# A change to a kernel

A Trainium2 kernel in raw Bass. Each change is traced through the code before it is run; then its result is given, and at the end why.

## The inputs

The reference program's inputs, by name, type and shape:

~~~text
x: float32 [1250, 512]
src: int32 [41250]
dst: int32 [41250]
edge_attr_512: float32 [41250, 512]
L0_gnn_virt_h: float32 [1, 512]
L0_gnn_virt_edge_index: int32 [2, 1]
L0_gnn_Wq: float32 [512, 512]
L0_gnn_Wk: float32 [512, 512]
L0_gnn_Wv: float32 [512, 512]
L0_gnn_bn_gamma: float32 [512]
L0_gnn_bn_beta: float32 [512]
L0_mix_w_qkv: float32 [512, 1536]
L0_mix_w_out: float32 [512, 512]
L0_mix_b_out: float32 [512]
L0_ffn_gate_w: float32 [8, 512]
L0_ffn_w1: float32 [8, 512, 128]
L0_ffn_b1: float32 [8, 128]
L0_ffn_w2: float32 [8, 128, 512]
L0_ffn_b2: float32 [8, 512]
L0_ffn_sw1: float32 [512, 512]
L0_ffn_sb1: float32 [512]
L0_ffn_sw2: float32 [512, 512]
L0_ffn_sb2: float32 [512]
L1_gnn_Wm: float32 [512, 512]
L1_gnn_bm: float32 [512]
L1_gnn_Wu: float32 [512, 1024]
L1_gnn_bu: float32 [512]
L1_gnn_gamma: float32 [512]
L1_gnn_beta: float32 [512]
L1_mix_qkv_w: float32 [1536, 512]
L1_mix_qkv_b: float32 [1536]
L1_mix_out_w: float32 [512, 512]
L1_mix_out_b: float32 [512]
L1_mix_ln_gamma: float32 [512]
L1_mix_ln_beta: float32 [512]
L1_ffn_attn_w: float32 [512, 1]
L1_ffn_attn_b: float32 [1]
L1_ffn_gate_w: float32 [512, 8]
L1_ffn_gate_b: float32 [8]
L1_ffn_w1: float32 [8, 512, 256]
L1_ffn_b1: float32 [8, 256]
L1_ffn_w2: float32 [8, 256, 512]
L1_ffn_b2: float32 [8, 512]
~~~

## The kernel

This version passes the check below. Parts that the changes do not touch are left out, as marked.

~~~python
import concourse.bass as bass
from concourse import mybir
from contextlib import ExitStack
import numpy as np
F32 = mybir.dt.float32
F32R = mybir.dt.float32r
BF16 = mybir.dt.bfloat16
FP16 = mybir.dt.float16
I32 = mybir.dt.int32
U32 = mybir.dt.uint32
U16 = mybir.dt.uint16
ALU = mybir.AluOpType
ACT = mybir.ActivationFunctionType
AX = mybir.AxisListType
ds = bass.ds
N = 1250
D = 512
# ... lines 18 to 20 left out
P = 125
NT = N // P
# ... lines 23 to 30 left out
EPS = 1e-5
class Kernel:
    def __init__(self, nc, ctx):
        self.nc, self.ctx = nc, ctx
        self.banks = ctx.enter_context(nc.psum_tensor("banks", [128, 8, 512], F32))
        self.sems = []
    def sem(self, name):
        self.sems.append(self.nc.alloc_semaphore(name=name))
        return self.sems[-1]
    def clear(self):
        self.nc.clear_and_free_semaphores(self.sems)
        self.nc.all_engine_barrier()
# ... lines 43 to 49 stand in the diff
        def sb(name, shape, dt):
            return ctx.enter_context(nc.sbuf_tensor(name, shape, dt))
# ... lines 52 to 67 left out
        oh_s = sb("oh_s", [128, GC, 3 * SW], BF16)
        oh_d = sb("oh_d", [128, GC, P + 1], F32R)
# ... lines 70 to 75 stand in the diff
        s_all = k.sem("s_all")
        s_tab = k.sem("s_tab")
# ... lines 78 to 80 left out
        s_oh = [k.sem(f"s_oh{c}") for c in range(GC)]
        s_use = [k.sem(f"s_use{c}") for c in range(GC)]
# ... lines 83 to 88 stand in the diff
        banks = k.banks
        block = ctx.enter_context(nc.Block())
        edge_h = edge_attr.rearrange("(c p) f -> c p f", p=EC)
        def visits(eng, t):
            v0 = eng.value_load(tab[0:1, 0, ds(t, 1)], min_val=0, max_val=NT * G)
            v1 = eng.value_load(tab[0:1, 1, ds(t, 1)], min_val=1, max_val=NT * G)
            return v0, v1
        @block.sync
        def _(sp):
            sp.dma_start(idx_i[:, 0, :], src).then_inc(s_idx, 16)
# ... lines 99 to 104 stand in the diff
                    g = sp.snap(nc.s_assert_within(v + shift - NT * G, 0, G - 1))
                    for c in range(GC):
# ... lines 107 to 112 stand in the diff
                      allow_small_or_imprecise_dtypes=True)
            pool.iota(iota_t[:, :, :], [[P, NT], [1, P + 1]], base=0, channel_multiplier=0,
                      allow_small_or_imprecise_dtypes=True)
            pool.iota(tcol[:, 0, :, :], [[P, NT], [0, G]], base=0, channel_multiplier=0,
                      allow_small_or_imprecise_dtypes=True)
            pool.iota(tcol[:, 1, :, :], [[P, NT], [0, G]], base=P, channel_multiplier=0,
                      allow_small_or_imprecise_dtypes=True)
            pool.iota(gnum[:, 0, :, :], [[0, NT], [1, G]], base=1, channel_multiplier=0,
                      allow_small_or_imprecise_dtypes=True)
            pool.iota(gnum[:, 1, :, :], [[0, NT], [-1, G]], base=G, channel_multiplier=0,
# ... lines 123 to 130 left out
            with pool.Fori(0, NT) as t:
                v0, v1 = visits(pool, t)
                with pool.Fori(v0, v1) as v:
                    for c in POOL_LO:
                        pool.wait_ge(s_hi[c], v + 1)
                        pool.wait_ge(s_use[c], v + 1)
                        pool.tensor_tensor(e_lo[:, c, :], raw[:, c, :], e_hi[:, c, :].bitcast(F32),
# ... lines 138 to 144 stand in the diff
            with act.Fori(0, NT) as t:
                v0, v1 = visits(act, t)
                with act.Fori(v0, v1) as v:
                    for c in range(GC):
                        act.wait_ge(s_raw[c], v * 16 + 16)
                        act.wait_ge(s_use[c], v + 1)
                        act.copy(e_hi[:, c, :], raw[:, c, :]).then_inc(s_hi[c], 1)
                act.wait_ge(s_fin, t + 1)
# ... lines 153 to 168 stand in the diff
            dve.tensor_reduce(gext[:, 0, :], dg, AX.X, ALU.max).then_inc(s_prep, 1)
            dve.tensor_reduce(gext[:, 1, :], dg, AX.X, ALU.min, negate=True).then_inc(s_prep, 1)
# ... lines 171 to 173 left out
            def link(ins):
                step[0] += 1
                ins.then_inc(s_prep, 1)
                dve.wait_ge(s_prep, step[0])
# ... lines 178 to 197 left out
            link(dve.tensor_scalar(tab[:, 2, :], lo, float(NT * G), None, ALU.add))
# ... lines 199 to 205 stand in the diff
                shift = dve.value_load(tab[0:1, 2, ds(t, 1)], min_val=0, max_val=2 * NT * G)
                with dve.Fori(v0, v1) as v:
                    g = dve.snap(nc.s_assert_within(v + shift - NT * G, 0, G - 1))
                    for c in range(GC):
                        chunk = ds(g * GC + c, 1)
                        dve.wait_ge(s_use[c], v + 1)
                        dve.tensor_scalar(oh_s[:, c, :], iota_s[:, :], src_f[:, chunk], None, ALU.is_equal)
                        tile_nodes = iota_t[:, ds(t, 1), :].rearrange("p a f -> p (a f)")
# ... lines 214 to 216 left out
                        if c not in POOL_LO:
# ... lines 218 to 227 stand in the diff
                pe.sem_inc(s_use[c], 1)
            pe.sem_inc(s_tr, 1)
            pe.wait_ge(s_tab, 1)
            with pe.Fori(0, NT) as t:
                v0, v1 = visits(pe, t)
                pe.wait_ge(s_ct, t + 1)
                pe.wait_ge(s_es, t + 1)
# ... lines 235 to 250 left out
                pe.matmul(banks[:P, 3, :], zero_b[:, 0:P], zero_b[:, :], start=False, stop=True).then_inc(s_fin, 1)
                pe.wait_ge(s_ct, t + 2)
                pe.wait_ge(s_tre, t + 1)
# ... lines 254 to 257 left out
class Weights:
    def __init__(self, k, sb, name, pieces, stages=2):
        self.pieces, self.stages = [], stages
        for dram, hi, lo in pieces:
            rows = min(max(1, STAGE // hi.shape[-1]), hi.shape[1])
            self.pieces += [((dram, r, rows), hi[:, r:r + rows], lo[:, r:r + rows])
                            for r in range(0, hi.shape[1], rows)] if len(hi.shape) == 3 else [((dram, 0, 0), hi, lo)]
        self.stage = sb(f"{name}_stage", [128, stages, STAGE], F32)
        self.s_in = [k.sem(f"s_{name}_w_in{b}") for b in range(stages)]
        self.s_hi = k.sem(f"s_{name}_w_hi")
        self.s_lo = k.sem(f"s_{name}_w_lo")
    def view(self, n):
        hi = self.pieces[n][1]
        rows, size = hi.shape[0], hi.free_size()
        flat = self.stage[:rows, n % self.stages, 0:size]
        return flat if len(hi.shape) == 2 else flat.rearrange("p (a b) -> p a b", b=hi.shape[-1])
    def load(self, sp, *chosen, first=0, last=None):
        for n, ((dram, r, rows), _, _) in list(enumerate(self.pieces))[first:last]:
# ... lines 276 to 282 left out
    def high(self, act):
        for n, (_, hi, _) in enumerate(self.pieces):
            act.wait_ge(self.s_in[n % self.stages], 16 * (n // self.stages + 1))
            act.copy(hi, self.view(n)).then_inc(self.s_hi, 1)
    def low(self, dve):
        for n, (_, hi, lo) in enumerate(self.pieces):
# ... lines 289 to 291 left out
        for n, (_, hi, lo) in enumerate(self.pieces):
# ... lines 293 to 296 left out
    def wait(self, pe, pieces=None):
# ... lines 298 to 306 left out
class Normed:
    def __init__(self, k, sb, name, x, mean, rstd, ident, bank, affine=None):
        self.k, self.x, self.mean, self.rstd, self.ident, self.bank = k, x, mean, rstd, ident, bank
        self.affine = affine
        self.xn = sb(f"{name}_xn", [P, 2, D], F32)
        self.hi = sb(f"{name}_hi", [128, KT, 2, P], F32R)
        self.lo = sb(f"{name}_lo", [128, KT, 2, P], F32R)
        self.s_xn = k.sem(f"s_{name}_xn")
        self.s_aff = k.sem(f"s_{name}_aff")
        self.s_xt = k.sem(f"s_{name}_xt")
        self.s_hi = k.sem(f"s_{name}_hi")
        self.s_lo = k.sem(f"s_{name}_lo")
        self.s_used = k.sem(f"s_{name}_used")
# ... lines 320 to 345 left out
    def high(self, act, i):
        for h in range(2):
            act.wait_ge(self.s_xt, 2 * i + h + 1)
            act.wait_ge(self.s_used, i + 1)
            act.copy(self.hi[:, :, h, :], self.psum(h)).then_inc(self.s_hi, 1)
# ... lines 351 to 362 left out
def chain(eng, sem, start=0):
    n = [start]
    def link(ins):
        n[0] += 1
# ... lines 367 to 411 stand in the diff
    with ExitStack() as ctx:
        def sb(name, shape, dt):
            return ctx.enter_context(nc.sbuf_tensor(name, shape, dt))
# ... lines 415 to 417 left out
        with ExitStack() as inner:
            def sbi(name, shape, dt):
                return inner.enter_context(nc.sbuf_tensor(name, shape, dt))
# ... lines 421 to 437 left out
            def _(sp):
                w.load(sp)
                late.load(sp)
            @block.gpsimd
            def _(pool):
                pool.memset(vs[:, :, :, DH:DH + 1], 1.0).then_inc(s_one, 1)
                late.split(pool)
# ... lines 445 to 481 left out
            def _(dve):
                dve.sem_inc(s_kl, 2)
                xt.rows(dve, 0)
                w.low(dve)
                xt.low(dve, 0)
                with dve.Fori(0, NP) as i:
                    xt.rows(dve, i + 1)
                    for a in range(4):
                        dve.wait_ge(s_kh, 4 * i + a + 1)
                        for e, (r0, r1) in enumerate(rows):
                            q0, q1 = rows[1 - e]
                            ins = dve.tensor_tensor(kst[q0:q1, 2 * a + e, kcols(i)], banks[r0:r1, 2 + a % 2, 0:2 * P],
                                                    kst[r0:r1, 2 * a + e, kcols(i)].bitcast(F32), ALU.subtract)
                        ins.then_inc(s_kl, 1)
                    xt.low(dve, i + 1)
# ... lines 497 to 507 left out
        on = sb("on", [P, 2, D // 2], F32)
# ... lines 509 to 522 left out
        block = ctx.enter_context(nc.Block())
        rows = ((0, 64), (64, 128))
# ... lines 525 to 591 left out
        def _(act):
# ... lines 593 to 598 left out
            def out(i, h):
# ... lines 600 to 602 left out
                act.copy(so[:, h % 2, :], banks[:DH + 1, 2 + h % 2, 0:2 * P]).then_inc(s_so, 1)
# ... lines 604 to 623 left out
        def _(dve):
# ... lines 625 to 634 left out
            def divide(i, q):
# ... lines 636 to 641 left out
                dve.reciprocal(zr[:, 1], zr[:, 0]).then_inc(s_n, 1)
# ... lines 643 to 687 left out
def batchnorm_phase(k, x, y, ones_n, gamma, beta):
    nc, banks = k.nc, k.banks
    with ExitStack() as ctx:
        def sb(name, shape, dt):
            return ctx.enter_context(nc.sbuf_tensor(name, shape, dt))
# ... lines 693 to 704 left out
        block = ctx.enter_context(nc.Block())
        def tile(a, t):
            return a[:, ds(t, 1), :].rearrange("p a f -> p (a f)")
        @block.sync
        def _(sp):
            sp.dma_start(row[:, 0, :], gamma.partition_broadcast(P)).then_inc(s_row, 16)
            sp.dma_start(row[:, 1, :], beta.partition_broadcast(P)).then_inc(s_row, 16)
        @block.tensor
        def _(pe):
            for t in range(NT):
                ins = pe.matmul(banks[:P, 0, :], ones_n[:P, :P], y[:, t, :], start=t == 0, stop=t == NT - 1)
            ins.then_inc(s_m, 1)
            pe.sem_inc(s_u, 2)
            for t in range(NT):
                pe.wait_ge(s_s, t + 1)
                pe.matmul(banks[:P, 1, :], ones_n[:P, :P], sq[:, t % 2, :], start=t == 0,
                          stop=t == NT - 1).then_inc(s_u, 1)
        @block.scalar
        def _(act):
            with act.Fori(0, NP) as i:
                for h in range(2):
                    act.wait_ge(s_d, 2 * i + h + 1)
                    act.wait_ge(s_u, 2 * i + h + 1)
                    act.activation(sq[:, h, :], tile(y, 2 * i + h), ACT.Square).then_inc(s_s, 1)
            act.wait_ge(s_c, 1)
            act.activation(inv[:, 1, :], inv[:, 0, :], ACT.Sqrt).then_inc(s_v, 1)
# ... lines 731 to 750 left out
        def _(pool):
            with pool.Fori(0, NP) as i:
                for h in range(2):
                    pool.wait_ge(s_o, 4 * i + 3 + h)
                    pool.tensor_tensor(tile(y, 2 * i + h), tile(y, 2 * i + h), tile(x, 2 * i + h),
                                       ALU.add).then_inc(s_p, 1)
def mix_phase(k, name, x, y, mean, rstd, ident, mask, head_cols, head_rows, wqkv, qkv_b, q_cols, wout, out_b, affine=None, base=None):
    nc, banks = k.nc, k.banks
    with ExitStack() as ctx:
        def sb(nm, shape, dt):
            return ctx.enter_context(nc.sbuf_tensor(f"{name}_{nm}", shape, dt))
        def sem(nm):
            return k.sem(f"s_{name}_{nm}")
# ... lines 764 to 768 left out
        rows = sb("rows", [P, 5, D], F32)
# ... lines 770 to 772 left out
        with ExitStack() as inner:
            def sbi(nm, shape, dt):
                return inner.enter_context(nc.sbuf_tensor(nm, shape, dt))
            wk = [sbi(f"{name}_wk{a}", [128, KT, D], F32R) for a in range(2)]
            wv = [sbi(f"{name}_wv{a}", [128, KT, D], F32R) for a in range(2)]
            wo = [sbi(f"{name}_wo{a}", [128, KT, D], F32R) for a in range(2)]
            wsrc = wqkv.rearrange("(c p) f -> p c f", p=128)
            w = Weights(k, sbi, f"{name}k", [
                (wsrc[:, :, D:2 * D], wk[0][:], wk[1][:]), (wsrc[:, :, 2 * D:3 * D], wv[0][:], wv[1][:])], stages=3)
            late = Weights(k, sbi, f"{name}l", [
                (wout.rearrange("(c p) f -> p c f", p=128), wo[0][:], wo[1][:]),
# ... lines 784 to 789 stand in the diff
            ones = sbi(f"{name}_ones", [P, 2], F32)
            kvm = sbi(f"{name}_kvm", [128, KT, 128], F32)
            ksm = sbi(f"{name}_ksm", [128, KT], F32)
            ks8f = sbi(f"{name}_ks8f", [128, KT, H], F32)
            hcol = sbi(f"{name}_hcol", [128, KT, H], F32)
            hrow = sbi(f"{name}_hrow", [H, KT, 128], F32)
            kvt = [sbi(f"{name}_kvt{a}", [128, KT, 128], F32R) for a in range(2)]
# ... lines 797 to 804 left out
            def _(sp):
                sp.dma_start(rows[:, 2, :], out_b.partition_broadcast(P)).then_inc(s_row, 16)
                sp.dma_start(hcol[:, :, :], head_cols).then_inc(s_row, 16)
                sp.dma_start(hrow[:, :, :], head_rows).then_inc(s_row, 16)
                if affine:
                    sp.dma_start(rows[:, 3, :], affine[0].partition_broadcast(P)).then_inc(s_row, 16)
                    sp.dma_start(rows[:, 4, :], affine[1].partition_broadcast(P)).then_inc(s_row, 16)
                if bias:
                    sp.dma_start(rows[:, 0, :], qkv_b[D:2 * D].partition_broadcast(P)).then_inc(s_row, 16)
                    sp.dma_start(rows[:, 1, :], qkv_b[2 * D:3 * D].partition_broadcast(P)).then_inc(s_row, 16)
                    sp.dma_start(bq[:, :], q_cols).then_inc(s_row, 16)
                w.load(sp)
                late.load(sp)
            nrow = 48 + (32 if affine else 0) + (48 if bias else 0)
            @block.gpsimd
            def _(pool):
                pool.memset(ones[:, :], 1.0).then_inc(s_one, 1)
                late.split(pool)
            @block.tensor
            def _(pe):
# ... lines 825 to 851 left out
                for j in range(KT):
# ... lines 853 to 855 left out
                    ins = product(pe, banks[:, 2 + j, :], kvt, wo, lambda a, b, c: (a[:, c, :], b[:, c, :]), [j])
# ... lines 857 to 862 stand in the diff
                    for h in range(2):
                        if bias:
                            act.wait_ge(s_kb, 2 * i + h + 1)
                            src = kf[:, h, :]
                        else:
                            act.wait_ge(s_kp, 2 * i + h + 1)
                            src = banks[:P, 2 + h, :]
                        act.activation(kx[:, h, 0, :], src, ACT.Exp)
                        act.activation(kx[:, h, 1, :], src, ACT.Relu).then_inc(s_ke, 1)
                    for h in range(2):
                        act.wait_ge(s_kf, 2 * i + h + 1)
                        act.copy(kh[:, h, :], kf[:, h, :]).then_inc(s_kh, 1)
                    for h in range(2):
# ... lines 876 to 879 left out
                        act.copy(vh[:, h, :], vf[:, h, :] if bias else banks[:P, 4 + h, :]).then_inc(s_vh, 1)
                    xt.high(act, i + 1)
                act.wait_ge(s_f, 3)
                act.copy(kvt[0][:, :, :], kvm[:, :, :]).then_inc(s_f, 1)
                for j in range(KT):
                    act.wait_ge(s_w, j + 1)
# ... lines 886 to 891 stand in the diff
                w.low(dve)
                xt.low(dve, 0)
                with dve.Fori(0, NP) as i:
# ... lines 895 to 955 left out
        block = ctx.enter_context(nc.Block())
        def tile(a, t):
            return a[:, ds(t, 1), :].rearrange("p a f -> p (a f)")
# ... lines 959 to 999 left out
        def _(act):
            def elu(i):
# ... lines 1002 to 1006 left out
                for f in range(KT):
                    act.wait_ge(s_qf, KT * i + f + 1)
                    act.copy(qp[0][:, f, :], qf[:, f, :]).then_inc(s_qh, 1)
# ... lines 1010 to 1012 left out
            with act.Fori(0, NP) as i:
                act.wait_ge(s_zr, i + 1)
                act.copy(zs[0][:, :], rz[:, 1, :]).then_inc(s_zh, 1)
                act.wait_ge(s_qz, i + 2)
                act.wait_ge(s_o, 2 * i + 1)
                act.copy(qs[0][:, :, :, :].rearrange("p c h n -> p c (h n)"), qz[:, :, :]).then_inc(s_sh, 1)
# ... lines 1019 to 1021 left out
        def _(dve):
# ... lines 1023 to 1043 left out
            with dve.Fori(0, NP) as i:
# ... lines 1045 to 1047 left out
                dve.reciprocal(rz[:, 1, :], rz[:, 0, :]).then_inc(s_zr, 1)
# ... lines 1049 to 1071 left out
        def _(pool):
            pool.sem_inc(s_y, 2)
            with pool.Fori(0, NP) as i:
                for h in range(2):
                    t = 2 * i + h
                    if once is not None:
                        pool.wait_ge(s_b, t + 1)
                    pool.wait_ge(s_t, t + 3)
                    pool.tensor_tensor(tile(y, t), tile(y, t), tmp[:, h, :], ALU.add).then_inc(s_y, 1)
def eps_of(name):
    return {"mix0": 1e-6, "mix1": 1e-8}[name]
def flat(a, t):
    return a[:, ds(t, 1), :].rearrange("p a f -> p (a f)")
def plain(a, b, c):
    return a[:, c, :], b[:, c, :]
def experts_phase(k, x, mean, rstd, ident, sel, gate_w, w1, sw1, w2, sw2, b1_cols, b2_rows):
    nc, banks = k.nc, k.banks
    EX, FT = 8, 12
    with ExitStack() as ctx:
        def sb(nm, shape, dt):
            return ctx.enter_context(nc.sbuf_tensor(f"moe_{nm}", shape, dt))
        def sem(nm):
            return k.sem(f"s_moe_{nm}")
# ... lines 1095 to 1105 left out
            (w1.rearrange("(c p) f -> p c f", p=128), v1[0][:], v1[1][:])])
        late = Weights(k, sb, "moel", [
# ... lines 1108 to 1113 stand in the diff
        iota8 = sb("iota8", [P, EX], F32)
        g1 = sb("g1", [P, 8, 2, EX], F32)
# ... lines 1116 to 1123 left out
        s_ct = sem("ct")
# ... lines 1125 to 1132 left out
        block = ctx.enter_context(nc.Block())
# ... lines 1134 to 1136 left out
        def _(sp):
            sp.dma_start(b1[:, :], b1_cols).then_inc(s_bl, 16)
            sp.dma_start(hp[0:EX, :, :].rearrange("p a b -> p (a b)"), sel[:, 0:4 * P]).then_inc(s_bl, 16)
            sp.dma_start(hr[0:EX, :, :].rearrange("p a b -> p (a b)"), sel[:, 4 * P:8 * P]).then_inc(s_bl, 16)
            sp.dma_start(g1[0:EX, 0:2, :, :].rearrange("p a b c -> p (a b c)")[:, 0:EX * 128 - 8 * P],
                         sel[:, 8 * P:EX * 128]).then_inc(s_bl, 16)
            w.load(sp)
            late.load(sp)
        @block.gpsimd
        def _(pool):
            pool.iota(iota8[:, :], [[1, EX]], base=0, channel_multiplier=0,
                      allow_small_or_imprecise_dtypes=True).then_inc(s_c0, 1)
            late.split(pool)
        @block.tensor
        def _(pe):
# ... lines 1152 to 1156 left out
            with pe.Fori(0, NP) as i:
# ... lines 1158 to 1163 left out
                for q, f in enumerate(order):
                    if q == 3:
# ... lines 1166 to 1169 left out
                        ins.then_inc(s_ct, 1)
# ... lines 1171 to 1184 left out
                for h in range(2):
# ... lines 1186 to 1191 left out
                        ins = product(pe, out, ht, v2, half_of(h), [f], first=False, last=q == FT - 1)
# ... lines 1193 to 1198 stand in the diff
            with act.Fori(0, NP) as i:
                act.wait_ge(s_gs, LINKS * i + 2)
                act.activation(g1[:, 1], g1[:, 0], ACT.Exp).then_inc(s_ge, 1)
                for q in range(FT + 1):
# ... lines 1203 to 1208 left out
                    if q:
# ... lines 1210 to 1214 left out
                        act.copy(ht[0][:, f, :, :].rearrange("p h n -> p (h n)"),
                                 (hp if f < EX else hr)[:, m % 2, :]).then_inc(s_hh, 1)
                xt.high(act, i + 1)
        @block.vector
# ... lines 1219 to 1224 stand in the diff
            dve.tensor_copy(flat_sel[:, 4 * P:8 * P], hr[0:EX, :, :].rearrange("p a b -> p (a b)")).then_inc(s_c0, 1)
# ... lines 1226 to 1233 left out
            with dve.Fori(0, NP) as i:
                xt.rows(dve, i + 1)
                n = [0]
                def link(ins):
                    n[0] += 1
                    ins.then_inc(s_gs, 1)
                    dve.wait_ge(s_gs, LINKS * i + n[0])
# ... lines 1241 to 1266 left out
                dve.wait_ge(s_ct, i + 1)
# ... lines 1268 to 1290 left out
def graph_phase(k, x, y, mean, rstd, ident, deg, counts_d, esum_d, wm, wu, bias_rows, gamma, beta):
    nc, banks = k.nc, k.banks
    with ExitStack() as ctx:
        def sb(nm, shape, dt):
            return ctx.enter_context(nc.sbuf_tensor(f"gn_{nm}", shape, dt))
        def sem(nm):
            return k.sem(f"s_gn_{nm}")
# ... lines 1298 to 1316 left out
        stats = sb("stats", [P, NT, nc.vector.BN_STATS_DIM], F32)
        mv = sb("mv", [P, NT, 2], F32)
# ... lines 1319 to 1324 left out
        s_ag = sem("ag")
# ... lines 1326 to 1335 left out
        s_ln, s_sq, s_f1, s_f2 = sem("ln"), sem("sq"), sem("f1"), sem("f2")
        block = ctx.enter_context(nc.Block())
# ... lines 1338 to 1340 left out
        def _(sp):
            def load(n):
                t = tile_of(sp, n)
                sp.wait_ge(s_cl, n + 1)
                sp.dma_start(cin[:, :, :], counts_d[ds(t, 1), :, :, :].rearrange("t p a d -> (t p) a d")).then_inc(s_in[0], 16)
                sp.wait_ge(s_e1, n + 1)
                sp.dma_start(ein[:, :], esum_d[ds(t, 1), :, :].rearrange("t p f -> (t p) f")).then_inc(s_in[1], 16)
# ... lines 1348 to 1360 left out
            for landed in s_in:
                sp.wait_ge(landed, (NT + 3) * 16)
        @block.gpsimd
        def _(pool):
            late.split(pool)
            pool.wait_ge(s_row, 32)
            with pool.Fori(0, NT) as t:
                pool.tensor_tensor(flat(y, t), flat(y, t), row[:, 1, :], ALU.add).then_inc(s_yb, 1)
        @block.tensor
        def _(pe):
            def sums(n, h):
# ... lines 1372 to 1377 left out
                ins.then_inc(s_ag, 1)
            pe.sem_inc(xt.s_used, 1)
            pe.sem_inc(s_ag, 1)
# ... lines 1381 to 1388 left out
            with pe.Fori(0, NP) as i:
                pe.wait_ge(s_ge, 2 * i + 1)
                for h in range(2):
# ... lines 1392 to 1396 left out
                    pe.transpose(banks[0:2, 6 + h, 0:P], ag[:, h, D:D + 2], ident[:P, :P]).then_inc(s_at, 1)
# ... lines 1398 to 1423 left out
        def _(act):
            def counts_high(n):
                act.wait_ge(s_in[0], n * 16 + 16)
                act.wait_ge(s_ag, n + 1)
                act.copy(cs[0][:, :, :], cin[:, :, :]).then_inc(s_ch, 1)
            act.sem_inc(s_ge, 1)
            for t in range(NT):
                act.wait_ge(s_xf, t + 1)
                act.copy(xa[0][:, t, :], xf[:, t % 2, :]).then_inc(s_xh, 1)
# ... lines 1433 to 1437 left out
            with act.Fori(0, NP) as i:
                act.wait_ge(s_mp, KT * i + 1)
                act.wait_ge(s_u, 2 * i + 1)
                for h in range(2):
                    act.wait_ge(s_at, 2 * i + h + 3)
                    act.copy(at[0][:, :, h, :], banks[:, 4 + h, 0:KT * P].rearrange("p (c n) -> p c n", n=P))
                    act.copy(gt[:, h, :], banks[0:2, 6 + h, 0:P]).then_inc(s_ah, 1)
                counts_high(2 * i + 3)
                for f in range(KT):
                    act.wait_ge(s_mp, KT * i + f + 2)
                    act.copy(mt[0][:, f, :, :].rearrange("p h n -> p (h n)"), banks[:, 6 + f % 2, 0:2 * P]).then_inc(s_mh, 1)
# ... lines 1449 to 1455 left out
            act.activation(lr[:, 1, :], lr[:, 0, :], ACT.Sqrt).then_inc(s_sq, 1)
        @block.vector
        def _(dve):
# ... lines 1459 to 1462 left out
            def average(n, h):
                t = tile_of(dve, n)
                dve.wait_ge(s_in[1], n * 16 + 16)
                dve.wait_ge(s_ag, n + 2)
# ... lines 1467 to 1470 left out
                dve.tensor_scalar(ag[:, h, 0:D], ag[:, h, 0:D], rd[:, 1, ds(t, 1)], None, ALU.mult).then_inc(s_e2, 1)
# ... lines 1472 to 1500 left out
            with dve.Fori(0, NP) as i:
# ... lines 1502 to 1520 left out
                for h in range(2):
# ... lines 1522 to 1524 left out
                    dve.tensor_tensor(flat(x, t), xf[:, h, :], og[:, h, :], ALU.add).then_inc(s_go, 1)
                xt.low(dve, i + 1)
                for h in range(2):
                    t = 2 * i + h
                    dve.wait_ge(s_go, t + 3)
                    dve.bn_stats(flat(stats, t), flat(x, t)).then_inc(s_bs, 1)
            dve.wait_ge(s_bs, NT)
            for t in range(NT):
                dve.bn_aggr(mv[:, t, :], stats[:, t, :]).then_inc(s_bs, 1)
            dve.wait_ge(s_bs, 2 * NT)
            dve.tensor_scalar(lr[:, 0, :], mv[:, :, 1], EPS, None, ALU.add).then_inc(s_ln, 1)
            dve.wait_ge(s_sq, 1)
            dve.reciprocal(lr[:, 2, :], lr[:, 1, :]).then_inc(s_ln, 1)
# ... lines 1538 to 1550 left out
def pooled_phase(k, x, mean, rstd, ident, attn_w, attn_b, gate_w, gate_b, w1, b1_cols, w2, b2):
    nc, banks = k.nc, k.banks
    EX, HT, TOP = 8, 2, 2
    with ExitStack() as ctx:
        def sb(nm, shape, dt):
            return ctx.enter_context(nc.sbuf_tensor(f"po_{nm}", shape, dt))
        def sem(nm):
            return k.sem(f"s_po_{nm}")
# ... lines 1559 to 1561 left out
        with ExitStack() as inner:
            def sbi(nm, shape, dt):
                return inner.enter_context(nc.sbuf_tensor(f"po_{nm}", shape, dt))
# ... lines 1565 to 1567 left out
            gb = sbi("gb", [1, EX], F32)
            xa = sbi("xa", [P, NT, D], F32)
            xw = sbi("xw", [P, 2, D], F32)
            sc = sbi("sc", [P, 2, NT], F32)
            top = sbi("top", [128, 2], F32)
            glob = sbi("glob", [128, 1], F32)
            tot = sbi("tot", [128, 1], F32)
            pl = sbi("pl", [128, KT], F32)
            r1 = sbi("r1", [1, 8, EX], F32)
# ... lines 1577 to 1582 stand in the diff
            @block.sync
            def _(sp):
                sp.dma_start(aw[:, :], attn_w.partition_broadcast(P)).then_inc(s_in, 16)
                sp.dma_start(ab[:, :], attn_b.partition_broadcast(P)).then_inc(s_in, 16)
                sp.dma_start(gw[:, :, :], gate_w.rearrange("(c p) e -> p c e", p=128)).then_inc(s_in, 16)
                sp.dma_start(gb[:, :], gate_b.partition_broadcast(1)).then_inc(s_in, 16)
            @block.gpsimd
            def _(pool):
                pool.memset(ones[:, :], 1.0)
                pool.iota(iota8[:, :], [[1, EX]], base=0, channel_multiplier=0,
                          allow_small_or_imprecise_dtypes=True).then_inc(s_c, 1)
                pool.wait_ge(s_s, 4)
# ... lines 1595 to 1600 stand in the diff
                        dve.tensor_scalar(xa[:, t, :], x[:, t, :], mean[:, t:t + 1], rstd[:, t:t + 1], ALU.subtract,
                                          ALU.mult).then_inc(s_x, 1)
                    if t >= 2:
                        dve.wait_ge(s_m, t - 1)
                        dve.tensor_reduce(sc[:, 0, t - 2:t - 1], xw[:, t % 2, :], AX.X, ALU.add).then_inc(s_w, 1)
                    if 1 <= t <= NT:
                        dve.wait_ge(s_x, t)
# ... lines 1608 to 1643 left out
                link(dve.reciprocal(r0[:, 7:8], r0[:, 6:7]))
                link(dve.tensor_scalar(gn[:, :], r0[:, 3:5], r0[:, 7:8], None, ALU.mult))
                dve.sem_inc(s_gb, 1)
                dve.wait_ge(s_gb, 2)
# ... lines 1648 to 1653 stand in the diff
                act.activation(r1[:, 2], r1[:, 1], ACT.Exp).then_inc(s_ge, 1)
            @block.tensor
# ... lines 1656 to 1701 left out
        block = ctx.enter_context(nc.Block())
        @block.sync
        def _(sp):
            e = [sp.value_load(chosen[0:1, j:j + 1], min_val=0, max_val=EX - 1) for j in range(TOP)]
            for j in range(TOP):
                sp.dma_start(b1[:, j * HT:(j + 1) * HT], b1_cols[ds(e[j], 1)].rearrange("a p f -> (a p) f"))\
                  .then_inc(s_b1, 16)
            w.load(sp, e)
            late.load(sp, e)
        @block.gpsimd
        def _(pool):
            late.split(pool)
# ... lines 1714 to 1739 left out
        def _(act):
# ... lines 1741 to 1744 left out
            with act.Fori(0, NP) as i:
                for f in range(FT):
# ... lines 1747 to 1751 left out
                    act.copy(ht[0][:, f, :, :].rearrange("p h n -> p (h n)"), hf[:, f % 2, :]).then_inc(s_hh, 1)
# ... lines 1753 to 1781 left out
def graph_transformer(nc, x_in, src, dst, edge_attr, ident_in, mask_in, head_cols, head_rows, sel_in, mean_in,
# ... lines 1783 to 1787 left out
    counts_d = nc.dram_tensor("edge_counts", [NT, P, NT, P], U16).ap()
    esum_d = nc.dram_tensor("edge_sums", [NT, P, D], F32).ap()
    with ExitStack() as ctx:
        k = Kernel(nc, ctx)
        ident = k.keep("ident", [128, 128], F32)
        mask = k.keep("mask", [128, 128], F32)
        ones_n = k.keep("ones_n", [128, 128], F32)
        mean = k.keep("mean", [P, NT], F32)
        rstd = k.keep("rstd", [P, NT], F32)
# ... lines 1797 to 1808 stand in the diff
                        sp.dma_start(ident[:, :], ident_in).then_inc(s_const, 16)
# ... lines 1810 to 1849 stand in the diff
                @block.sync
                def _(sp):
                    for t in range(NT):
                        sp.dma_start(out[t * P:(t + 1) * P, :], y[:, t, :]).then_inc(s_out, 16)
                    sp.wait_ge(s_out, NT * 16)
# ... lines 1855 to 1904 left out
~~~

## The check

Each version is built for the chip and then run in the instruction-level simulator with its race detector on. The run must end, and the outputs must be finite and agree with the reference within bounds. A version can fail by a data race, a semaphore race, a deadlock, NaN or inf, wrong values, a read of memory that it has not written, or a refusal by the build. The simulator fills memory that was never written with NaN and refuses most reads of bytes that still belong to an earlier tile. The race detector takes semaphore waits and drains, with what follows from them, as order. Queue order serves between TensorE's matmuls and transposes, except in the row-tile case below; on another engine it does not order a compute instruction's write after an earlier compute instruction's read, whatever the distance. It also counts as data races, when nothing orders them, two engines on one PSUM bank and 32-partition quadrant, reads included; two matmuls from different row tiles of one tiling mode into one bank and quadrant; and two Pool instructions in which different Q7 cores both read or both write the same 16 partitions, the cores being counted from each operand's start partition. A wait on an engine's compute instruction covers its earlier compute instructions. Most reads of SBUF or PSUM bytes last written under another tensor's name are refused, padding included.

## Change 1, to the kernel above

~~~diff
--- before.py
+++ after.py
@@ -43,7 +43,7 @@
         self.sems = []
     def keep(self, name, shape, dt):
         return self.ctx.enter_context(self.nc.sbuf_tensor(name, shape, dt))
-def edge_phase(k, src, dst, edge_attr, counts, esum, deg, ident):
+def edge_phase(k, src, dst, edge_attr, counts, counts_d, esum_d, deg, ident, x_in, x, stats):
     nc = k.nc
     ctx = ExitStack()
     with ctx:
@@ -70,6 +70,7 @@
         oh_db = sb("oh_db", [128, GC, P + 1], BF16)
         zero_b = sb("zero_b", [128, D], BF16)
         ct = sb("ct", [128, 3 * SW], F32)
+        es = sb("es", [P, 2, D], F32)
         s_idx = k.sem("s_idx")
         s_iota = k.sem("s_iota")
         s_prep = k.sem("s_prep")
@@ -83,6 +84,9 @@
         s_fin = k.sem("s_fin")
         s_ct = k.sem("s_ct")
         s_es = k.sem("s_es")
+        s_ste = k.sem("s_ste")
+        s_stc = k.sem("s_stc")
+        s_x = k.sem("s_x")
         s_deg = k.sem("s_deg")
         s_tr = k.sem("s_tr")
         s_tre = k.sem("s_tre")
@@ -99,6 +103,8 @@
             sp.dma_start(idx_i[:, 1, :], dst).then_inc(s_idx, 16)
             sp.wait_ge(s_tab, 1)
             with sp.Fori(0, NT) as t:
+                sp.dma_start(x[:, ds(t, 1), :].rearrange("p a f -> p (a f)"),
+                             x_in[ds(t * P, P), :]).then_inc(s_x, 16)
                 v0, v1 = visits(sp, t)
                 shift = sp.value_load(tab[0:1, 2, ds(t, 1)], min_val=0, max_val=2 * NT * G)
                 with sp.Fori(v0, v1) as v:
@@ -107,6 +113,8 @@
                         sp.wait_ge(s_lo[c], v + 1)
                         sp.dma_start(raw[:, c, :], edge_h[ds(GC * g + c, 1), :, :].rearrange("a p f -> (a p) f"))\
                           .then_inc(s_raw[c], 16)
+            sp.wait_ge(s_stc, NT * 16)
+            sp.wait_ge(s_ste, NT * 16 + 32)
         @block.gpsimd
         def _(pool):
             pool.iota(iota_s[:, :], [[1, 3 * SW]], base=0, channel_multiplier=0,
@@ -138,7 +146,8 @@
                                            ALU.subtract).then_inc(s_lo[c], 1)
         @block.scalar
         def _(act):
-            act.sem_inc(s_deg, 1)
+            act.sem_inc(s_es, 1)
+            act.sem_inc(s_ste, 32)
             act.sem_inc(s_ct, 1)
             act.sem_inc(s_tre, 1)
             act.wait_ge(s_tab, 1)
@@ -153,16 +162,27 @@
                 act.wait_ge(s_tr, t + 1)
                 act.wait_ge(s_deg, t + 1)
                 act.copy(ct[:P, :].rearrange("p (b f) -> p b f", b=3), banks[:P, 0:3, 0:SW]).then_inc(s_ct, 1)
+                act.wait_ge(s_ste, t * 16 + 16)
+                slot = act.snap(nc.s_assert_within(t % 2, 0, 1))
+                act.copy(es[:, ds(slot, 1), :].rearrange("p a f -> p (a f)"), banks[:P, 3, :]).then_inc(s_es, 1)
                 act.wait_ge(s_tr, t + 2)
                 act.copy(counts[:, ds(t, 1), 0:8, :].rearrange("p t (b a) f -> p (t b) (a f)", b=2),
                                banks[:P, 4:6, 0:4 * P])
                 act.copy(counts[:, ds(t, 1), 8:NT, :].rearrange("p t a f -> p (t a f)"),
                                banks[:P, 6, 0:2 * P]).then_inc(s_tre, 1)
+                act.wait_ge(s_es, t + 2)
+                act.dma_start(esum_d[ds(t, 1), :, :].rearrange("t p f -> (t p) f"),
+                              es[:, ds(slot, 1), :].rearrange("p a f -> p (a f)")).then_inc(s_ste, 16)
+                act.wait_ge(s_tre, t + 2)
+                act.dma_start(counts_d[ds(t, 1), :, :, :].rearrange("t p a d -> (t p) a d"),
+                              counts[:, ds(t, 1), :, :].rearrange("p t a d -> p (t a) d")).then_inc(s_stc, 16)
+            stats.root(act)
         @block.vector
         def _(dve):
             dve.wait_ge(s_idx, 32)
             dve.tensor_copy(src_f[:, :], idx_i[:, 0, :]).then_inc(s_prep, 1)
             dve.tensor_copy(dst_f[:, :], idx_i[:, 1, :]).then_inc(s_prep, 1)
+            dve.memset(ct[:, :], 0.0)
             dve.memset(zero_b[:, :], 0.0).then_inc(s_prep, 1)
             dve.wait_ge(s_prep, 3)
             dg = dst_f[:, :].rearrange("p (g c) -> p g c", c=GC)
@@ -199,7 +219,6 @@
             for c in range(GC):
                 if c not in POOL_LO:
                     dve.sem_inc(s_lo[c], 1)
-            dve.sem_inc(s_es, 1)
             dve.sem_inc(s_tab, 1)
             with dve.Fori(0, NT) as t:
                 v0, v1 = visits(dve, t)
@@ -218,10 +237,14 @@
                             dve.wait_ge(s_hi[c], v + 1)
                             dve.tensor_tensor(e_lo[:, c, :], raw[:, c, :], e_hi[:, c, :].bitcast(F32),
                                               ALU.subtract).then_inc(s_lo[c], 1)
-                dve.wait_ge(s_fin, t + 1)
-                dve.wait_ge(s_ct, t + 2)
-                dve.tensor_reduce(deg[:, ds(t, 1)], ct[:P, :], AX.X, ALU.add).then_inc(s_deg, 1)
-                dve.tensor_copy(esum[:, ds(t, 1), :].rearrange("p a f -> p (a f)"), banks[:P, 3, :]).then_inc(s_es, 1)
+                stats.tile(dve, t, s_x)
+                before = dve.snap(nc.s_assert_within((t + NT - 1) % NT, 0, NT - 1))
+                dve.wait_ge(s_ct, t + 1)
+                dve.tensor_reduce(deg[:, ds(before, 1)], ct[:P, :], AX.X, ALU.add).then_inc(s_deg, 1)
+            dve.wait_ge(s_ct, NT + 1)
+            dve.wait_ge(s_deg, NT)
+            dve.tensor_reduce(deg[:, NT - 1:NT], ct[:P, :], AX.X, ALU.add)
+            stats.finish(dve)
         @block.tensor
         def _(pe):
             for c in range(GC):
@@ -367,45 +390,47 @@
         ins.then_inc(sem, 1)
         eng.wait_ge(sem, n[0])
     return link
-def statistics(k, name, x, mean, rstd, again=None):
-    nc = k.nc
-    with ExitStack() as ctx:
-        stats = ctx.enter_context(nc.sbuf_tensor(f"{name}_stats", [P, NT, nc.vector.BN_STATS_DIM], F32))
-        mv = ctx.enter_context(nc.sbuf_tensor(f"{name}_mv", [P, NT, 2], F32))
-        var = ctx.enter_context(nc.sbuf_tensor(f"{name}_var", [P, 2, NT], F32))
-        s_bn = k.sem(f"s_{name}_bn")
-        s_ag = k.sem(f"s_{name}_ag")
-        s_st = k.sem(f"s_{name}_st")
-        s_sq = k.sem(f"s_{name}_sq")
-        block = ctx.enter_context(nc.Block())
-        @block.vector
-        def _(dve):
-            with dve.Fori(0, NT) as t:
-                dve.bn_stats(stats[:, ds(t, 1), :].rearrange("p a f -> p (a f)"),
-                             x[:, ds(t, 1), :].rearrange("p a f -> p (a f)")).then_inc(s_bn, 1)
-            dve.wait_ge(s_bn, NT)
-            for t in range(NT):
-                dve.bn_aggr(mv[:, t, :], stats[:, t, :]).then_inc(s_ag, 1)
-            dve.wait_ge(s_ag, NT)
-            link = chain(dve, s_st)
-            link(dve.tensor_copy(mean[:, 0:NT], mv[:, :, 0]))
-            link(dve.tensor_scalar(var[:, 0, :], mv[:, :, 1], EPS, None, ALU.add))
-            dve.wait_ge(s_sq, 1)
-            link(dve.reciprocal(rstd[:, 0:NT], var[:, 1, :]))
-            if again is not None:
-                link(dve.tensor_tensor(var[:, 0, :], rstd[:, 0:NT], rstd[:, 0:NT], ALU.mult))
-                link(dve.tensor_tensor(var[:, 0, :], var[:, 0, :], mv[:, :, 1], ALU.mult))
-                link(dve.tensor_scalar(var[:, 0, :], var[:, 0, :], EPS, None, ALU.add))
-                dve.wait_ge(s_sq, 2)
-                link(dve.reciprocal(again[:, 0:NT], var[:, 1, :]))
-                link(dve.tensor_tensor(again[:, :], again[:, :], rstd[:, :], ALU.mult))
-        @block.scalar
-        def _(act):
-            act.wait_ge(s_st, 2)
-            act.activation(var[:, 1, :], var[:, 0, :], ACT.Sqrt).then_inc(s_sq, 1)
-            if again is not None:
-                act.wait_ge(s_st, 6)
-                act.activation(var[:, 1, :], var[:, 0, :], ACT.Sqrt).then_inc(s_sq, 1)
+class Stats:
+    def __init__(self, k, sb, name, x, mean, rstd, again=None):
+        self.x, self.mean, self.rstd, self.again = x, mean, rstd, again
+        self.stats = sb(f"{name}_stats", [P, NT, k.nc.vector.BN_STATS_DIM], F32)
+        self.mv = sb(f"{name}_mv", [P, NT, 2], F32)
+        self.var = sb(f"{name}_var", [P, 2, NT], F32)
+        self.s_bn = k.sem(f"s_{name}_bn")
+        self.s_ag = k.sem(f"s_{name}_ag")
+        self.s_st = k.sem(f"s_{name}_st")
+        self.s_sq = k.sem(f"s_{name}_sq")
+    def tile(self, dve, t, landed=None):
+        if landed is not None:
+            dve.wait_ge(landed, t * 16 + 16)
+        dve.bn_stats(flat(self.stats, t), flat(self.x, t)).then_inc(self.s_bn, 1)
+    def tiles(self, dve):
+        with dve.Fori(0, NT) as t:
+            self.tile(dve, t)
+    def finish(self, dve):
+        mean, rstd, again, mv, var = self.mean, self.rstd, self.again, self.mv, self.var
+        dve.wait_ge(self.s_bn, NT)
+        for t in range(NT):
+            dve.bn_aggr(mv[:, t, :], self.stats[:, t, :]).then_inc(self.s_ag, 1)
+        dve.wait_ge(self.s_ag, NT)
+        link = chain(dve, self.s_st)
+        link(dve.tensor_copy(mean[:, :], mv[:, :, 0]))
+        link(dve.tensor_scalar(var[:, 0, :], mv[:, :, 1], EPS, None, ALU.add))
+        dve.wait_ge(self.s_sq, 1)
+        link(dve.reciprocal(rstd[:, :], var[:, 1, :]))
+        if again is not None:
+            link(dve.tensor_tensor(var[:, 0, :], rstd[:, :], rstd[:, :], ALU.mult))
+            link(dve.tensor_tensor(var[:, 0, :], var[:, 0, :], mv[:, :, 1], ALU.mult))
+            link(dve.tensor_scalar(var[:, 0, :], var[:, 0, :], EPS, None, ALU.add))
+            dve.wait_ge(self.s_sq, 2)
+            link(dve.reciprocal(again[:, :], var[:, 1, :]))
+            link(dve.tensor_tensor(again[:, :], again[:, :], rstd[:, :], ALU.mult))
+    def root(self, act):
+        act.wait_ge(self.s_st, 2)
+        act.activation(self.var[:, 1, :], self.var[:, 0, :], ACT.Sqrt).then_inc(self.s_sq, 1)
+        if self.again is not None:
+            act.wait_ge(self.s_st, 6)
+            act.activation(self.var[:, 1, :], self.var[:, 0, :], ACT.Sqrt).then_inc(self.s_sq, 1)
 def attention_phase(k, x, y, mean, rstd, counts, ident, Wq, Wk, Wv):
     nc = k.nc
     banks = k.banks
@@ -784,6 +809,7 @@
                 (wsrc[:, :, 0:D], wq[0][:], wq[1][:])])
             xt = Normed(k, sbi, f"{name}k", x, mean, rstd, ident, 0, gb)
             kx = sbi(f"{name}_kx", [P, 2, 2, D], F32)
+            stats = Stats(k, sbi, f"{name}s", x, base[0], base[1], again=rstd) if base else None
             kf = sbi(f"{name}_kf", [P, 2, D], F32)
             kh, kl, vh, vl = (sbi(f"{name}_{nm}", [P, 2, D], F32R) for nm in ("kh", "kl", "vh", "vl"))
             vf = sbi(f"{name}_vf", [P, 2, D], F32) if bias else None
@@ -857,6 +883,8 @@
                     ins.then_inc(s_w, 1)
             @block.scalar
             def _(act):
+                if stats:
+                    stats.root(act)
                 w.high(act)
                 xt.high(act, 0)
                 with act.Fori(0, NP) as i:
@@ -886,6 +914,9 @@
                     act.copy(kvw[0][:, j, :], banks[:, 2 + j, :]).then_inc(s_wh, 1)
             @block.vector
             def _(dve):
+                if stats:
+                    stats.tiles(dve)
+                    stats.finish(dve)
                 dve.wait_ge(s_row, nrow)
                 dve.memset(banks[:, 6:8, :], 0.0).then_inc(s_one, 1)
                 xt.rows(dve, 0)
@@ -1108,6 +1139,7 @@
             (w2.rearrange("e p f -> p e f"), v2[0][:, 0:EX], v2[1][:, 0:EX]),
             (sw2.rearrange("(c p) f -> p c f", p=128), v2[0][:, EX:], v2[1][:, EX:])])
         xt = Normed(k, sb, "moex", x, mean, rstd, ident, 0)
+        stats = Stats(k, sb, "st1", x, mean, rstd)
         ht = [sb(f"ht{a}", [128, FT, 2, P], F32R) for a in range(2)]
         hr = sb("hr", [128, 2, 2 * P], F32)
         hp = sb("hp", [128, 2, 2 * P], F32)
@@ -1193,6 +1225,7 @@
                     ins.then_inc(s_o, 1)
         @block.scalar
         def _(act):
+            stats.root(act)
             w.high(act)
             xt.high(act, 0)
             act.wait_ge(s_bl, 64)
@@ -1219,6 +1252,8 @@
         def _(dve):
             dve.sem_inc(s_hl, 3)
             dve.sem_inc(s_y, 2)
+            stats.tiles(dve)
+            stats.finish(dve)
             dve.wait_ge(s_bl, 64)
             flat_sel = sel_r[:, :, :].rearrange("p e m -> p (e m)")
             dve.tensor_copy(flat_sel[:, 0:4 * P], hp[0:EX, :, :].rearrange("p a b -> p (a b)"))
@@ -1577,6 +1612,7 @@
             r0 = sbi("r0", [1, 8], F32)
             gn = sbi("gn", [1, TOP], F32)
             iota8 = sbi("iota8", [1, EX], F32)
+            stats = Stats(k, sbi, "st3", x, mean, rstd)
             s_in, s_c, s_x, s_m, s_w, s_s = sem("in"), sem("c"), sem("x"), sem("m"), sem("w"), sem("s")
             s_all, s_e, s_pl, s_gl, s_ge, s_gb = sem("all"), sem("e"), sem("pl"), sem("gl"), sem("ge"), sem("gb")
             block = inner.enter_context(nc.Block())
@@ -1595,6 +1631,8 @@
                 pool.partition_all_reduce(glob[:, :], top[:, 0:1], 128, bass.bass_isa.ReduceOp.max).then_inc(s_all, 1)
             @block.vector
             def _(dve):
+                stats.tiles(dve)
+                stats.finish(dve)
                 dve.wait_ge(s_in, 64)
                 for t in range(NT + 2):
                     if t < NT:
@@ -1648,6 +1686,7 @@
                 dve.tensor_copy(gcol[:, :], banks[:P, 3, 0:TOP])
             @block.scalar
             def _(act):
+                stats.root(act)
                 act.wait_ge(s_s, 5)
                 act.activation(sc[:, 1, :], sc[:, 0, :], ACT.Exp, bias=top[:P, 1:2]).then_inc(s_e, 1)
                 act.wait_ge(s_s, 10)
@@ -1797,12 +1836,14 @@
         again = k.keep("again", [P, NT], F32)
         deg = k.keep("deg", [P, NT], F32)
         s_const = k.sem("s_const")
-        s_x = k.sem("s_x")
-        s_store = k.sem("s_store")
-        with ExitStack() as outer:
-            counts = outer.enter_context(nc.sbuf_tensor("counts", [P, NT, NT, P], U16))
+        with ExitStack() as rows:
+            x = rows.enter_context(nc.sbuf_tensor("rows_x", [P, NT, D], F32))
+            y = rows.enter_context(nc.sbuf_tensor("rows_y", [P, NT, D], F32))
             with ExitStack() as inner:
-                esum = inner.enter_context(nc.sbuf_tensor("esum", [P, NT, D], F32))
+                def sb(name, shape, dt):
+                    return inner.enter_context(nc.sbuf_tensor(name, shape, dt))
+                counts = sb("counts", [P, NT, NT, P], U16)
+                stats = Stats(k, sb, "st0", x, mean, rstd)
                 with nc.Block() as block:
                     @block.sync
                     def _(sp):
@@ -1810,40 +1851,17 @@
                         sp.dma_start(mask[:, :], mask_in).then_inc(s_const, 16)
                         sp.dma_start(ones_n[:, :], mean_in).then_inc(s_const, 16)
                         sp.wait_ge(s_const, 48)
-                edge_phase(k, src, dst, edge_attr, counts, esum, deg, ident)
-                with nc.Block() as block:
-                    @block.sync
-                    def _(sp):
-                        for t in range(NT):
-                            sp.dma_start(counts_d[t], counts[:, t, :, :]).then_inc(s_store, 16)
-                            sp.dma_start(esum_d[t], esum[:, t, :]).then_inc(s_store, 16)
-                        sp.wait_ge(s_store, 2 * NT * 16)
-        with ExitStack() as rows:
-            x = rows.enter_context(nc.sbuf_tensor("rows_x", [P, NT, D], F32))
-            y = rows.enter_context(nc.sbuf_tensor("rows_y", [P, NT, D], F32))
-            with ExitStack() as inner:
-                counts = inner.enter_context(nc.sbuf_tensor("counts_back", [P, NT, NT, P], U16))
-                with nc.Block() as block:
-                    @block.sync
-                    def _(sp):
-                        for t in range(NT):
-                            sp.dma_start(x[:, t, :], x_in[t * P:(t + 1) * P, :]).then_inc(s_x, 16)
-                            sp.dma_start(counts[:, t, :, :], counts_d[t]).then_inc(s_x, 16)
-                        sp.wait_ge(s_x, 2 * NT * 16)
-                statistics(k, "st0", x, mean, rstd)
+                edge_phase(k, src, dst, edge_attr, counts, counts_d, esum_d, deg, ident, x_in, x, stats)
                 attention_phase(k, x, y, mean, rstd, counts, ident, wq, wk, wv)
             batchnorm_phase(k, x, y, ones_n, bn_gamma, bn_beta)
             k.clear()
             mix_phase(k, "mix0", x, y, mean, rstd, ident, mask, head_cols, head_rows, mix0_wqkv, None, None, mix0_wout, mix0_bout)
             x, y = y, x
-            statistics(k, "st1", x, mean, rstd)
             experts_phase(k, x, mean, rstd, ident, sel_in, f0_gate, f0_w1, f0_sw1, f0_w2, f0_sw2, f0_b1, f0_b2)
             k.clear()
-            statistics(k, "st2", x, mean, rstd, again)
             mix_phase(k, "mix1", x, y, mean, again, ident, mask, head_cols, head_rows, mix1_wqkv, mix1_b, mix1_bq, mix1_wout, mix1_bout,
                       affine=(mix1_gamma, mix1_beta), base=(mean, rstd))
             graph_phase(k, x, y, mean, rstd, ident, deg, counts_d, esum_d, gn_wm, gn_wu, gn_bias, gn_gamma, gn_beta)
-            statistics(k, "st3", y, mean, rstd)
             pooled_phase(k, y, mean, rstd, ident, f1_attn_w, f1_attn_b, f1_gate_w, f1_gate_b, f1_w1, f1_b1, f1_w2, f1_b2)
             s_out = k.sem("s_out")
             with nc.Block() as block:
~~~

### Trace

1. Hunks in order.
 - `edge_phase` gains `counts_d, esum_d, x_in, x, stats`.
 - It also gains `es` [P,2,D] F32 and the semaphores `s_ste`, `s_stc`, `s_x`.
 - sync: one x-row DMA per tile on `s_x`, and tail waits on `s_stc` and `s_ste`.
 - scalar: pre-increments change (`s_deg` dropped; `s_es` 1 and `s_ste` 32 added). It now copies bank 3 to `es`, stores `es` and `counts`, and runs `stats.root`.
 - vector: `ct` memset, `stats.tile`, the degree reduce delayed by one tile, `stats.finish`.
 - `statistics` becomes class `Stats`, folded into the mix1, experts and pooled blocks.
 - Top level: `x`, `y` and `counts` now live through the edge phase; the store and load-back blocks go.

2. Degree chain. Scalar no longer adds to `s_deg`, and its tile 0 has `act.wait_ge(s_deg, t + 1)`, which needs 1. Could this hang?
 - Vector tile 0 waits `s_ct` >= 1, met by `act.sem_inc(s_ct, 1)`, reduces the zeroed `ct` into `deg[9]`, and sets `s_deg` to 1.
 - Scalar then copies `ct`, so `s_ct` = 2. Vector tile 1 waits 2 and writes `deg[0]`, so `s_deg` = 2.
 - At t = 9 vector writes `deg[8]`, so `s_deg` = 10. Scalar writes `ct`, so `s_ct` = 11 = NT + 1, and the tail reduce rewrites `deg[9]` after `s_deg` >= 10.
 - No cycle: vector's tile 0 reduce needs nothing from scalar's tile 0 copy.
 - The memset of `ct` precedes the `zero_b` memset that `dve.wait_ge(s_prep, 3)` covers, so the first reduce reads written bytes.

3. Bank 3. PE begins tile t with `pe.wait_ge(s_es, t + 1)`.
 - Tile 0 needs 1, from scalar's pre-increment. Tile 1 needs 2, from the `es` copy of tile 0.
 - Scalar reads bank 3 after `s_fin`. PE passes `s_ct` >= t+2 and may transpose, but scalar reads the transposes from banks 4 to 6, after `s_tr` t+2.
 - Vector no longer reads bank 3. Every PE write to it in the next tile waits for the copy.

4. Stores on scalar. `act.wait_ge(s_es, t + 2)` equals 1 + (t+1) increments, so the `es` store follows its own copy. `s_tre` t+2 likewise covers both `counts` copies, the first through the later one. Operands are SBUF to DRAM, with dtypes equal (F32 to F32, U16 to U16) on a queue that may issue DMAs. `s_stc` is waited on only once, for the total 160.

5. Reuse of `es`. Slots alternate t % 2, guarded by `act.wait_ge(s_ste, t * 16 + 16)` with 32 pre-added.
 - t = 0 waits 16, and t = 1 waits 32; both are met by the pre-increment alone.
 - t = 2 waits 48 before rewriting slot 0, which should mean that store 0 has finished.
 - By then scalar has issued store 0 (end of t = 0) and store 1 (end of t = 1), both adding 16 to `s_ste`, and nothing on scalar waited for store 0.
 - The value 48 can therefore be reached by 8 from store 0 and 8 from store 1, or by all of store 1.
 - Does the queue order their completion? The Trainium skill on DMA says completion is not FIFO per issuing engine, and that two DMAs in flight sharing one semaphore can let the wait pass before the earlier one has landed. The question stays open as a fault: different increments can meet this wait.
 - t = 5 is the same: it waits 96 = 32 + 64, so it means stores 0 to 3, while store 4 is also in flight.

6. The x rows. Sync issues `x` tile t at the head of its tile, `.then_inc(s_x, 16)`; vector waits `landed, t * 16 + 16` after its visits of tile t.
 - Can row DMA 1 be in flight at vector's wait for 16? Sync's only gate between row DMA 0 and row DMA 1 is `sp.wait_ge(s_lo[c], v + 1)`, and each visit v needs only the low part of visit v - 1.
 - So sync finishes issuing the last raw load of tile 0 one visit ahead, then issues row DMA 1, while vector may still be in the last visit of tile 0.
 - Sync never waits on `s_x`. The value 16 can come partly from row DMA 0 and partly from row DMA 1.
 - A middle trip, t = 4, waits 80 and row DMA 5 may add to it. Only t = 9, waiting 160, is the total of every increment.
 - Here too the ordering needed is one which no printed wait supplies.

7. Other users for contrast: `s_raw[c]` has one DMA in flight per semaphore, because the next load waits for `s_lo[c]`, which follows the use of the landed data. That line closes the same doubt for `raw`.

8. `Stats` in the other blocks.
 - mix1: `Stats(..., base[0], base[1], again=rstd)` writes `mean`, `rstd`, `again`. The names map correctly, since the `rstd` parameter is `again`.
 - Vector finishes before `xt.rows(dve, 0)`, and scalar's `stats.root` comes first in its queue: it waits `s_st` 2, then 6, each produced before vector's `s_sq` wait. No cycle.
 - For mix0, `base` is None and `stats` is None. Experts and pooled follow the same order.

9. Removed blocks: the old total waits on `s_x` and `s_store`. The tail waits `s_stc` 160 and `s_ste` 192 replace the store waits. The last `s_x` is covered by vector's wait of 160. `counts` stays under its own name into attention, so no load-back is needed.

10. Space: `x` and `y` (40,960 bytes) plus `es` (4,096) replace `esum` (20,480) in the edge phase. The rest of that phase's buffers are left out, so the total cannot be formed.

11. Weighing. Deadlock and uninitialised reads close. Two waits stand on sums shared by DMAs in flight together: `s_x` at t = 0 to 8, and `s_ste` from t = 2. The `s_x` wait is met first. The data hazard behind the `s_ste` wait (`es` rewritten under a store) follows from the same fault, but the ambiguous wait is the thing met. The forecast is a semaphore race, with a data race as second choice.

Verdict before the run: it fails with a semaphore race (chance of passing: 14 in 100).

### Result

The version failed with a semaphore race.

~~~text
SemaphoreRace: DVE (I-7708) waits for semaphore $145 s_x >= 16, which can be met by SP (I-91) (incremented it to 16) and also by SP (I-91) (incremented it to 32): on hardware the wait may pass after either.
~~~

## Trying a fix

Step 6 found this: DVE waits for `s_x` >= 16, while SP's I-91 increments to 16 and then 32. Step 5 found the same slip on `s_ste`. Each wait needs no later DMA unordered beside the counted ones: gate SP's next row, and await every issued `es` store.

~~~diff
--- before.py
+++ after.py
@@ -114,4 +114,5 @@
                         sp.dma_start(raw[:, c, :], edge_h[ds(GC * g + c, 1), :, :].rearrange("a p f -> (a p) f"))\
                           .then_inc(s_raw[c], 16)
+                sp.wait_ge(s_x, t * 16 + 16)
             sp.wait_ge(s_stc, NT * 16)
             sp.wait_ge(s_ste, NT * 16 + 32)
@@ -163,5 +164,5 @@
                 act.wait_ge(s_deg, t + 1)
                 act.copy(ct[:P, :].rearrange("p (b f) -> p b f", b=3), banks[:P, 0:3, 0:SW]).then_inc(s_ct, 1)
-                act.wait_ge(s_ste, t * 16 + 16)
+                act.wait_ge(s_ste, t * 16 + 32)
                 slot = act.snap(nc.s_assert_within(t % 2, 0, 1))
                 act.copy(es[:, ds(slot, 1), :].rearrange("p a f -> p (a f)"), banks[:P, 3, :]).then_inc(s_es, 1)
~~~

Row DMA t + 1 now follows SP's wait for all 16 * (t + 1) increments, so it is ordered after what DVE counts. At scalar tile t, 32 + 16 * t is the pre-increment plus every store issued; tile 0 needs 32 and has it. Neither wait needs a later instruction, so no deadlock follows. No memory or semaphore is added. The remaining risk is a fault elsewhere in the change that this one hid. Chance of passing: 84 in 100.

The patched version passed the check.

The pass confirms that the `s_x` wait was the fault reported; the `s_ste` line was not tested alone, and the patched version was not run on a chip. The patch cures both waits. It gives up two overlaps: row t + 1 is no longer issued before row t has landed, and store t - 1 no longer runs beside the next `es` copy, so the two slots of `es` no longer serve that overlap.

## Why change 1 failed

The deciding rule: a DMA's increment that a wait did not count must be ordered after that wait, or after the increments that it counted. The message applies it to the row loads. The Trainium skill's DMA page agrees: when DMAs in flight share a semaphore, a later one's early engine completions can fill the count before the earlier one has landed.

Before the change, the blocks for rows and stores each issued all their DMAs and then waited once for the total, `2 * NT * 16`.

The trace in hindsight. The forecast was right. Step 6 decided it: it named the `s_x` wait and row DMA 1 as the second contributor. Recounted: `s_deg` 10 and `s_ct` 11 after tile 9, `s_ste` total 192, `s_stc` total 160.

Step 5's second fault, `s_ste` from t = 2 (48 = 32 + 16 with stores 0 and 1 both issued), was not reached by the failing run. The patched version does not have it: the wait of t * 16 + 32 is the pre-increment plus all t stores issued so far. Step 10's space doubt rested on left-out lines; the run shows that the failing version was built.

To carry over. When a load or store loop is moved from one total wait to per-trip waits on a shared DMA semaphore, check at each wait that every increment of that semaphore which the threshold does not count is ordered after the wait or after the increments that it counts.
